# A change to a kernel

A Trainium2 kernel in Tile. Each change is traced through the code before it is run; then its result is given, and at the end why.

## The inputs

From the reference program:

~~~python
kernel_name = 'mk_flamingo_gated_d4_seqx_r4_a2a067'
~~~

The reference program's inputs, by name, type and shape:

~~~text
x: float32 [16, 128, 256]
ctx_1024: float32 [16, 128, 256]
fside_Bx1xSxS2_0: float32 [16, 1, 128, 128]
mask_BxSxS2_bk0: bool [16, 128, 128]
mask_BxS2_bk0: bool [16, 128]
g_xattn: float32 [4]
g_ffn: float32 [4]
L0_xattn_Wq: float32 [256, 256]
L0_xattn_bq: float32 [256]
L0_xattn_Wk: float32 [256, 256]
L0_xattn_bk: float32 [256]
L0_xattn_Wv: float32 [256, 256]
L0_xattn_bv: float32 [256]
L0_xattn_Wo: float32 [256, 256]
L0_xattn_bo: float32 [256]
L0_ffn_router_w: float32 [8, 256]
L0_ffn_gate_w: float32 [8, 704, 256]
L0_ffn_up_w: float32 [8, 704, 256]
L0_ffn_down_w: float32 [8, 256, 704]
L1_xattn_Wq: float32 [256, 256]
L1_xattn_bq: float32 [256]
L1_xattn_Wk: float32 [256, 256]
L1_xattn_bk: float32 [256]
L1_xattn_Wv: float32 [256, 256]
L1_xattn_bv: float32 [256]
L1_xattn_Wout: float32 [256, 256]
L1_xattn_bout: float32 [256]
L1_ffn_gate_w: float32 [8, 256]
L1_ffn_gate_bias: float32 [8]
L1_ffn_w1: float32 [8, 512, 256]
L1_ffn_w2: float32 [8, 256, 512]
L1_ffn_w3: float32 [8, 512, 256]
L1_ffn_sw1: float32 [512, 256]
L1_ffn_sw2: float32 [256, 512]
L1_ffn_sw3: float32 [512, 256]
L2_xattn_Wq: float32 [256, 256]
L2_xattn_bq: float32 [256]
L2_xattn_Wk: float32 [256, 256]
L2_xattn_bk: float32 [256]
L2_xattn_Wv: float32 [256, 256]
L2_xattn_bv: float32 [256]
L2_xattn_Wo: float32 [256, 256]
L2_xattn_bo: float32 [256]
L2_ffn_phi_w: float32 [2048, 256]
L2_ffn_phi_b: float32 [2048]
L2_ffn_expert_w: float32 [64, 256, 256]
L2_ffn_expert_b: float32 [64, 256]
L3_xattn_W_Q: float32 [256, 1024]
L3_xattn_W_K: float32 [256, 1024]
L3_xattn_W_V: float32 [256, 1024]
L3_xattn_W_O: float32 [1024, 256]
L3_ffn_Wq: float32 [256, 512]
L3_ffn_bq: float32 [512]
L3_ffn_bn_gamma: float32 [64]
L3_ffn_bn_beta: float32 [64]
L3_ffn_sub_key0: float32 [32, 32]
L3_ffn_sub_key1: float32 [32, 32]
L3_ffn_expert_down: float32 [256, 256]
L3_ffn_expert_up: float32 [256, 256]
~~~

## The kernel

This version passes the check below. Parts that the changes do not touch are left out, as marked.

~~~python
from contextlib import ExitStack
import numpy as np
import concourse.bacc as bacc
import concourse.bass as bass
import concourse.tile as tile
from concourse import mybir
from concourse._compat import with_exitstack
from concourse.bass_utils import run_bass_kernel_spmd
from concourse.masks import make_identity
F32 = mybir.dt.float32
I32 = mybir.dt.int32
BF16 = mybir.dt.bfloat16
AF = mybir.ActivationFunctionType
ALU = mybir.AluOpType
AX = mybir.AxisListType
P = 128
B, S, D = 16, 128, 256
NH = 16
NG, GT = 4, 512
ENGINES = {mybir.EngineType.PE, mybir.EngineType.Activation, mybir.EngineType.DVE, mybir.EngineType.Pool}
HUGE = 2.0 ** 100
SENT = -1.0e30
FOUND = 1.0e30
WSLOT = 4352
NBLK0 = B * S // P + 7
NBLK1 = 2 * B * S // P + 7
FEW0 = B * S // P + 4
FEW1 = 2 * B * S // P + 4
@with_exitstack
def flamingo_gated(ctx: ExitStack, tc: tile.TileContext, a, out):
    nc = tc.nc
    const = ctx.enter_context(tc.tile_pool(name="const", bufs=1))
    resid = ctx.enter_context(tc.tile_pool(name="resid", bufs=1))
    xtp = ctx.enter_context(tc.tile_pool(name="xtp", bufs=4))
    wp = ctx.enter_context(tc.tile_pool(name="wp", bufs=4))
    small = ctx.enter_context(tc.tile_pool(name="small", bufs=6))
    row = ctx.enter_context(tc.tile_pool(name="row", bufs=4))
    psum = ctx.enter_context(tc.tile_pool(name="psum", bufs=8, space=bass.MemoryType.PSUM))
    def bank(name):
        return psum.tile([P, 512], F32, tag="ps", name=name)
    def broadcast(ap, n):
        return ap.rearrange("(o n) -> o n", o=1).to_broadcast([P, n])
    xb = [resid.tile([P, D], F32, tag=f"x{b}", name=f"x{b}") for b in range(B)]
    def load_x(b):
        nc.sync.dma_start(out=xb[b], in_=a["x"][b])
    for b in range(2):
        load_x(b)
    gates = const.tile([P, 8], F32, name="gates")
# ... lines 49 to 51 left out
    def gate_x(layer):
        return gates[:, layer : layer + 1]
    def gate_f(layer):
        return gates[:, 4 + layer : 5 + layer]
    ident = const.tile([P, P], F32, name="ident")
    make_identity(nc, ident)
    nhalf = const.tile([P, 1], F32, name="nhalf")
    nc.gpsimd.memset(nhalf, -0.5)
    ones = const.tile([P, P], F32, name="ones")
    nc.gpsimd.memset(ones, 1.0)
    before = const.tile([P, P], F32, name="before")
# ... lines 63 to 65 left out
    def counting(n, step, name):
        i = const.tile([P, n], I32, name=f"{name}i")
        nc.gpsimd.iota(i, pattern=[[step, n]], base=0, channel_multiplier=0)
        f = const.tile([P, n], F32, name=name)
        nc.vector.tensor_copy(f, i)
        return f
    count = counting(P, 1, "count")
    steps = counting(16, P, "steps")
    tiles = counting(2 * B, P, "tiles")
    parti = const.tile([P, 1], I32, name="parti")
    nc.gpsimd.iota(parti, pattern=[[0, 1]], base=0, channel_multiplier=1)
    part = const.tile([P, 1], F32, name="part")
    nc.vector.tensor_copy(part, parti)
    pari = const.tile([P, 1], I32, name="pari")
    nc.vector.tensor_scalar(pari, parti, 4, 1, ALU.arith_shift_right, ALU.bitwise_and)
    parity = const.tile([P, 2], F32, name="parity")
    nc.vector.tensor_copy(parity[:, 1:2], pari)
    nc.vector.tensor_scalar(parity[:, 0:1], parity[:, 1:2], -1.0, 1.0, ALU.mult, ALU.add)
    part1 = const.tile([P, 1], F32, name="part1")
    nc.vector.tensor_scalar(part1, part, 1.0, None, ALU.add)
    sparei = const.tile([P, NBLK1], I32, name="sparei")
    nc.gpsimd.iota(sparei, pattern=[[P, NBLK1]], base=2 * B * S + 1, channel_multiplier=1)
    spare = const.tile([P, NBLK1], F32, name="spare")
# ... lines 89 to 92 left out
    def load_slot(src, cols, name, queue=nc.sync):
        t = wp.tile([P, WSLOT], F32, tag="w", name=name)
        queue.dma_start(out=t[:, 0:cols], in_=src)
        return t
    aw = {}
    def load_attention(layer):
        t = wp.tile([P, WSLOT], F32, tag="w", name=f"aw{layer}")
# ... lines 100 to 123 left out
        for n, at in enumerate((3600, 0)):
# ... lines 125 to 136 left out
    ctxp = ctx.enter_context(tc.tile_pool(name="ctxp", bufs=2))
    ctxT = {}
    def load_context(g):
        t = ctxp.tile([P, 2, GT], F32, tag="ctxT", name="ctxT")
        nc.sync.dma_start(out=t, in_=a["ctxT"][:, :, g * GT : (g + 1) * GT])
        ctxT[g] = t
# ... lines 143 to 147 left out
    def rsqrt(dst, src, eps):
        n = src.shape[-1]
        ve = small.tile([P, n], F32, tag=f"ve{n}", name="ve")
        nc.gpsimd.tensor_scalar(ve, src, eps, 1.0, ALU.add, ALU.mult)
        nc.gpsimd.tensor_tensor(dst, ve, nhalf.to_broadcast([P, n]), ALU.pow)
    def mean_rstd(src, eps=1e-5):
        st = small.tile([P, 6], F32, tag="st", name="st")
        nc.vector.bn_stats(out=st, in_=src)
        mv = small.tile([P, 2], F32, tag="mv", name="mv")
        nc.vector.bn_aggr(out=mv, in_=st)
        rs = small.tile([P, 1], F32, tag="rs", name="rs")
        rsqrt(rs, mv[:, 1:2], eps)
        return mv, rs
    def transposed(src, dst):
        pt = bank("pt")
        for c in range(2):
            nc.tensor.transpose(pt[:, c * P : (c + 1) * P], src[:, c * P : (c + 1) * P], ident)
        nc.scalar.copy(dst, pt[:, 0:256].rearrange("p (c t) -> p c t", c=2))
    class Norm:
        def __init__(self, into, keep=None, store=None):
            self.into, self.keep, self.store = into, keep, store
            self.known, self.rows = {}, {}
        def stats(self, b):
            self.known[b] = mean_rstd(xb[b])
        def apply(self, b):
            mv, rs = self.known.pop(b)
            xn = self.keep[b] if self.keep is not None else row.tile([P, D], F32, tag="xn", name="xn")
            nc.vector.tensor_scalar(xn, xb[b], mv[:, 0:1], rs, ALU.subtract, ALU.mult)
            if self.store is not None:
                nc.sync.dma_start(out=self.store[b * S : (b + 1) * S, :], in_=xn)
            self.rows[b] = xn
        def turn(self, b):
            transposed(self.rows.pop(b), self.into(b))
        def whole(self, b):
            self.stats(b)
            self.apply(b)
            self.turn(b)
    def in_groups(tiles, n, make):
        def into(b):
            if b % n == 0:
                tiles[b // n] = make()
            return tiles[b // n][:, :, b % n * S : (b % n + 1) * S]
        return into
    def add_gated(b, ps, gate):
        nc.vector.scalar_tensor_tensor(xb[b], ps, gate, xb[b], ALU.mult, ALU.add)
    def pipeline(n, *stages):
        for t in range(n + len(stages) - 1):
            for k, stage in enumerate(stages):
                if 0 <= t - k < n:
                    stage(t - k)
    def xattn64(layer, wqk, wvo, bias, after=()):
        G = 2
# ... lines 200 to 203 left out
        with ExitStack() as es:
            gp = es.enter_context(tc.tile_pool(name=f"qkv{layer}", bufs=2))
            ap = es.enter_context(tc.tile_pool(name=f"att{layer}", bufs=2))
            kTs, qTs, vs, xnTs, probs, oTs = {}, {}, {}, {}, {}, {}
            def keys(g, c):
                if c == 0:
                    if g + 1 < NG:
                        load_context(g + 1)
                    kTs[g] = wp.tile([P, WSLOT], F32, tag="w", name="kT")[:, 0:4096].rearrange("p (c t) -> p c t", c=8)
                pk = bank("pk")
                for k in range(2):
                    nc.tensor.matmul(
                        pk, lhsT=wk[:, k, c * P : (c + 1) * P], rhs=ctxT[g][:, k, :], start=(k == 0), stop=(k == 1)
                    )
                nc.scalar.copy(kTs[g][:, c, :], pk)
            def queries(g, c):
                if c == 0:
                    qTs[g] = gp.tile([P, 8, gt], F32, tag="qT", name="qT")
                pq = bank("pq")
                for i in range(2):
                    for k in range(2):
                        nc.tensor.matmul(
                            pq[:, i * gt : (i + 1) * gt], lhsT=wq[:, k, (c + i) * P : (c + i + 1) * P],
                            rhs=xnTs[g][:, k, :], start=(k == 0), stop=(k == 1),
                        )
                nc.scalar.copy(qTs[g][:, c : c + 2, :], pq.rearrange("p (c t) -> p c t", c=2))
            def value_rows(b, n):
                if n == 0:
                    vs[b] = gp.tile([P, NH * 64], F32, tag="v", name="v", bufs=3)
                pv = bank("pv")
                for k in range(2):
                    nc.tensor.matmul(
                        pv, lhsT=ctxT[b // 4][:, k, b % 4 * S : (b % 4 + 1) * S], rhs=wv[:, k, n * 512 : (n + 1) * 512],
                        start=(k == 0), stop=(k == 1),
                    )
                nc.vector.tensor_copy(vs[b][:, n * 512 : (n + 1) * 512], pv)
            norm = Norm(in_groups(xnTs, G, lambda: gp.tile([P, 2, gt], F32, tag="xqT", name="xqT"))).whole
            def scores(b, half):
# ... lines 242 to 254 left out
                for j in range(2):
                    e = ap.tile([P, 4, S], F32, tag="e", name="e", bufs=8)
# ... lines 257 to 259 left out
                    mx = small.tile([P, 4], F32, tag="mx", name="mx")
# ... lines 261 to 264 left out
            def normalise(b):
                for e in probs[b][1].values():
                    rec = small.tile([P, 4], F32, tag="rec", name="rec")
                    nc.vector.tensor_reduce(rec, e, AX.X, ALU.add)
                    nc.vector.reciprocal(rec, rec)
                    nc.gpsimd.tensor_tensor(e, e, rec.unsqueeze(2).to_broadcast([P, 4, S]), ALU.mult)
            def turn(b, half):
                tiles = probs[b][1]
                for j in range(2):
                    e = tiles[half, j]
                    pe = bank("pe")
                    for c in range(4):
                        nc.tensor.transpose(pe[:, c * P : (c + 1) * P], e[:, c, :], ident)
                    eT = ap.tile([P, 4, S], F32, tag="eT", name="eT", bufs=6)
                    nc.scalar.copy(eT, pe.rearrange("p (c q) -> p c q", c=4))
                    tiles[half, j] = eT
            def values(b, half):
                if half == 0:
                    oTs[b] = ap.tile([P, 8, S], F32, tag="oT", name="oT")
# ... lines 284 to 293 left out
            def output(b):
                oT = oTs.pop(b)
                po = bank("po")
                for k in range(8):
                    nc.tensor.matmul(po[:, 0:D], lhsT=oT[:, k, :], rhs=wo[:, k, :], start=(k == 0), stop=(k == 7))
                add_gated(b, po[:, 0:D], gate_x(layer))
            for t in range(B + 7 + len(after)):
                for half in range(2):
# ... lines 302 to 309 left out
                    if 0 <= t - 3 < B:
                        value_rows(t - 3, half)
                    if half == 0 and t < B:
                        norm(t)
                    if 0 <= t - 5 < B:
# ... lines 315 to 322 left out
    def xattn16(layer, bias=None, after=None, joining=None):
        w = aw[layer]
        G = 2
        gt = G * S
        after, logits, choose = after
        with ExitStack() as es:
            gp = es.enter_context(tc.tile_pool(name=f"qkv{layer}", bufs=2))
            ap = es.enter_context(tc.tile_pool(name=f"att{layer}", bufs=2))
            wq, wk, wo, bq, bk, tgbo = (w[k] for k in ("wq", "wk", "wo", "bq", "bk", "tgbo"))
            vbuf = []
            for n in range(3):
                v = gp.tile([P, 8, 48], F32, tag=f"v{n}", name="v", bufs=1)
# ... lines 335 to 337 left out
            def keys(g):
                b = g * G
                cT = ctxT[b // 4][:, :, b % 4 * S : (b % 4 + G) * S]
                kT = gp.tile([P, 2, 2, gt], F32, tag="kT", name="kT", bufs=3)
# ... lines 342 to 355 left out
            def value_rows(b):
# ... lines 357 to 366 left out
                )
                if b % 4 == 3 and (b // 4 + 2 <= NG or layer < 2):
                    load_context((b // 4 + 2) % NG)
            def queries(g):
                qT = gp.tile([P, 2, gt], F32, tag="qT", name="qT")
# ... lines 372 to 384 left out
            def fetch(b):
                src, picks, _ = joining
                joined[b] = []
                for i in range(picks):
                    y = gp.tile([P, D], F32, tag=f"got{i}", name=f"got{i}", bufs=4)
                    r0 = (i * B + b) * S
                    nc.sync.dma_start(out=y, in_=src[r0 : r0 + S, :])
                    joined[b].append(y)
            def join(b):
                if b + 3 < B:
                    fetch(b + 3)
                for i, y in enumerate(joined.pop(b)):
                    add_gated(b, y, joining[2](i, b))
            norm = Norm(in_groups(xnTs, G, lambda: gp.tile([P, 2, gt], F32, tag="xqT", name="xqT")))
            def output_bias(b):
                nc.gpsimd.tensor_tensor(xb[b], xb[b], tgbo, ALU.add)
            def scores(b):
# ... lines 402 to 411 left out
                mx = small.tile([P, NH], F32, tag="mx16", name="mx", bufs=3)
                scored[b] = [], mx
                for j in range(4):
                    sc = banks[j].rearrange("p (c k) -> p c k", c=4)
                    if bias is None:
                        nc.vector.tensor_reduce(mx[:, 4 * j : 4 * j + 4], sc, AX.X, ALU.max, negate=True)
                    else:
                        e = ap.tile([P, 4, S], F32, tag="e", name="e", bufs=12)
# ... lines 420 to 427 left out
            def exps(b):
                tiles, mx = scored.pop(b)
                sums[b] = small.tile([P, NH], F32, tag="sums", name="sums", bufs=3)
                probs[b] = []
                for j, sc in enumerate(tiles):
                    e = sc
                    if bias is None:
                        e = ap.tile([P, 4, S], F32, tag="e", name="e", bufs=8)
# ... lines 436 to 442 left out
            def normalise(b):
                rec = sums.pop(b)
                nc.vector.reciprocal(rec, rec)
                if bias is not None:
                    nc.vector.tensor_scalar(rec, rec, added.pop(b)[1], None, ALU.mult)
                for j, e in enumerate(probs[b]):
                    r = rec[:, 4 * j : 4 * j + 4].unsqueeze(2).to_broadcast([P, 4, S])
                    nc.gpsimd.tensor_tensor(e, e, r, ALU.mult)
            def turn(b):
                for j, e in enumerate(probs[b]):
                    pe = bank("pe")
                    for c in range(4):
                        nc.tensor.transpose(pe[:, c * P : (c + 1) * P], e[:, c, :], ident)
                    eT = ap.tile([P, 4, S], F32, tag="eT", name="eT", bufs=8)
                    if bias is None and j % 2 == 0:
                        nc.vector.tensor_copy(eT, pe.rearrange("p (c q) -> p c q", c=4))
                    else:
                        nc.scalar.copy(eT, pe.rearrange("p (c q) -> p c q", c=4))
                    probs[b][j] = eT
            def values(b):
# ... lines 463 to 472 left out
                oT = ap.tile([P, 2, S], F32, tag="oT", name="oT")
                nc.scalar.copy(oT, av[:, 0:256].rearrange("p (c t) -> p c t", c=2))
                heads[b] = oT
            def output(b):
                oT = heads.pop(b)
                outs[b] = bank("po")
                for k in range(2):
                    nc.tensor.matmul(outs[b][:, 0:D], lhsT=oT[:, k, :], rhs=wo[:, k, :], start=(k == 0), stop=(k == 1))
            def add(b):
                add_gated(b, outs.pop(b)[:, 0:D], gate_x(layer))
            added = {}
            bias_load = bias_make = None
            if bias is not None:
                bias_load, make = bias
                def bias_make(b):
                    added[b] = make(b)
            sign = 1.0 if bias is None else -1.0
            if joining is not None:
                for b in range(3):
                    fetch(b)
            stages = (
# ... lines 494 to 496 left out
                (7, add),
                (0, join if joining is not None else None),
                (0, norm.stats),
                (7, after.stats),
# ... lines 501 to 514 left out
            with tc.manual_schedule(engines=ENGINES):
                for t in range(-1, B + 9):
                    for lag, stage in stages:
                        if stage == value_rows:
                            if t % 2 and (t + 1) // 2 < B // G:
                                keys((t + 1) // 2)
                            if t % 2 == 0 and 0 < t // 2 <= B // G:
                                queries(t // 2 - 1)
                        if stage is not None and 0 <= t - lag < B:
                            stage(t - lag)
    def norm_stage(keep=None):
        xnT = {}
        return Norm(in_groups(xnT, 4, lambda: xtp.tile([P, 2, GT], F32, tag="xnT", name="xnT")), keep), xnT
    def pick_mask(pool, vals, best, k, mask):
        top = pool.tile([P, 8], F32, tag="top", name="top")
        nc.vector.memset(top, SENT)
        nc.vector.tensor_copy(top[:, 0:k], best[:, 0:k])
        rep = pool.tile([P, 16], F32, tag="rep", name="rep")
        nc.vector.match_replace(out=rep, in_to_replace=top, in_values=vals, imm_value=FOUND)
        nc.vector.tensor_scalar(mask, rep[:, 0:8], FOUND, None, ALU.is_equal)
    class Routing:
        def __init__(self, layer, pool, npicks, nblk, wr):
            self.layer, self.pool, self.nblk, self.wr = layer, pool, nblk, wr
            self.masks = [pool.tile([P, B, 8], F32, tag=f"mask{i}", name=f"mask{i}") for i in range(npicks)]
            self.all = self.masks[0]
            if npicks > 1:
                self.all = pool.tile([P, B, 8], F32, name="maskall")
            self.cum = pool.tile([P, B + 1, 8], F32, name="cum")
            nc.gpsimd.memset(self.cum[:, 0, :], 0.0)
        def logits(self, b, xT):
            pr = bank("pr")
            for k in range(2):
                nc.tensor.matmul(pr[:, 0:8], lhsT=xT[:, k, :], rhs=self.wr[:, k, :], start=(k == 0), stop=(k == 1))
            return pr[:, 0:8]
        def choose(self, b, vals):
            best = self.pool.tile([P, 8], F32, tag="best", name="best", bufs=2)
            nc.vector.max(out=best, in_=vals)
            pick_mask(self.pool, vals, best, 1, self.masks[0][:, b, :])
            if len(self.masks) > 1:
                pick_mask(self.pool, vals, best, 2, self.all[:, b, :])
                nc.vector.tensor_tensor(self.masks[1][:, b, :], self.all[:, b, :], self.masks[0][:, b, :], ALU.subtract)
            nc.vector.tensor_tensor(self.cum[:, b + 1, :], self.cum[:, b, :], self.all[:, b, :], ALU.add)
        def solve(self):
            nblk, cum = self.nblk, self.cum
            with tc.tile_pool(name=f"solve{self.layer}", bufs=1) as pool:
                self.fill(pool, nblk, cum)
        def fill(self, pool, nblk, cum):
            pn = bank("pn")
# ... lines 563 to 571 left out
            over = pool.tile([P, 8, 16], F32, name="over")
            ends = []
            for i in range(4):
                t = pool.tile([P, 16], F32, tag=f"ends{i}", name=f"ends{i}")
# ... lines 576 to 587 left out
            place = pool.tile([P, B, 8], F32, name="place")
# ... lines 589 to 593 left out
            at = pool.tile([P, n, B], F32, name="at")
            for i, m in enumerate(self.masks):
                own = pool.tile([P, B, 8], F32, tag="own", name="own")
                nc.vector.tensor_tensor(own, place, m, ALU.mult)
                nc.vector.tensor_reduce(at[:, i, :], own, AX.X, ALU.add)
            ati = pool.tile([P, n * B], I32, name="ati")
            nc.vector.tensor_copy(ati, at.rearrange("p n b -> p (n b)"))
            blki = pool.tile([P, n * B], I32, name="blki")
            nc.vector.tensor_scalar(blki, ati, 7, None, ALU.arith_shift_right)
            rowi = pool.tile([P, n * B], I32, name="rowi")
            nc.vector.tensor_scalar(rowi, ati, P - 1, None, ALU.bitwise_and)
            blk = pool.tile([P, n * B], F32, name="blk")
            nc.vector.tensor_copy(blk, blki)
            row = pool.tile([P, n * B], F32, name="row")
            nc.vector.tensor_copy(row, rowi)
            inblk = pool.tile([P, n * B, nblk], F32, name="inblk")
            nc.vector.tensor_tensor(
                inblk, blk.unsqueeze(2).to_broadcast([P, n * B, nblk]),
                count[:, 0:nblk].unsqueeze(1).to_broadcast([P, n * B, nblk]), ALU.is_equal,
            )
            high = pool.tile([P, n * B, nblk], BF16, name="high")
            nc.vector.tensor_tensor(
                high, inblk, tiles[:, 0 : n * B].unsqueeze(2).to_broadcast([P, n * B, nblk]), ALU.mult
            )
            low = pool.tile([P, n * B, nblk], BF16, name="low")
            nc.vector.tensor_scalar(low, inblk, part1, None, ALU.mult)
            found = bank("found")
            for i in range(n * B):
                hot = pool.tile([P, P], BF16, tag="hot", name="hot", bufs=4)
                nc.vector.tensor_scalar(hot, count, row[:, i : i + 1], None, ALU.is_equal)
                for k, t in enumerate((high, low)):
                    nc.tensor.matmul(
                        found[:, 0:nblk], lhsT=hot, rhs=t[:, i, :],
                        start=(i == 0 and k == 0), stop=(i == n * B - 1 and k == 1),
                    )
            tok = pool.tile([P, nblk], I32, name="tok")
            nc.vector.tensor_scalar(tok, found[:, 0:nblk], -1.0, None, ALU.add)
            self.source = self.pool.tile([P, nblk], I32, name="source")
            nc.vector.tensor_scalar(self.source, tok, B * S - 1, None, ALU.bitwise_and)
            idle = pool.tile([P, nblk], F32, name="idle")
            nc.vector.scalar_tensor_tensor(idle, found[:, 0:nblk], 0.0, spare[:, 0:nblk], ALU.is_equal, ALU.mult)
            self.target = self.pool.tile([P, nblk], I32, name="target")
            nc.vector.tensor_tensor(self.target, tok, idle, ALU.add)
            past = pool.tile([P, nblk, 8], F32, name="past")
            nc.vector.tensor_tensor(
                past, end[:, 8:16].unsqueeze(1).to_broadcast([P, nblk, 8]),
                count[:, 0:nblk].unsqueeze(2).to_broadcast([P, nblk, 8]), ALU.is_le,
            )
            expert = pool.tile([P, nblk], F32, name="expert")
            nc.vector.tensor_reduce(expert, past, AX.X, ALU.add)
            nc.vector.tensor_scalar(expert, expert, 7.0, float(P), ALU.min, ALU.mult)
            self.rows = self.pool.tile([P, nblk], I32, name="rows")
            nc.vector.tensor_scalar(self.rows, expert, part, None, ALU.add)
            self.used = self.pool.tile([P, 1], I32, name="used")
            nc.vector.tensor_copy(self.used, end[:, 15:16])
    def sorted_experts(routing, src, inter, few, lead=None):
        layer, nblk = routing.layer, routing.nblk
        nic = (inter + P - 1) // P
        width = 4 * inter + nic * D
        table = src.rearrange("e p c -> (e p) c")
        cuts = [(i0, min(256, inter - i0)) for i0 in range(0, inter, 256)]
        with ExitStack() as es:
            mp = es.enter_context(tc.tile_pool(name=f"moe{layer}", bufs=2))
            weights, tokens, hidden, hiddenT = {}, {}, {}, {}
            def fetch(out, of, rows, j):
                nc.gpsimd.indirect_dma_start(
                    out=out, out_offset=None, in_=of,
                    in_offset=bass.IndirectOffsetOnAxis(ap=rows[:, j : j + 1], axis=0),
                )
            def load(j):
                load_weights(j)
                load_tokens(j)
            def load_weights(j):
                w = wp.tile([P, WSLOT], F32, tag="w", name=f"we{layer}")
                fetch(w[:, 0:width], table, routing.rows, j)
                weights[j] = w
            def load_tokens(j):
                xr = mp.tile([P, D], F32, tag="xr", name="xr", bufs=5)
                fetch(xr, normed[layer], routing.source, j)
                tokens[j] = xr
            def turn_tokens(j):
                xT = mp.tile([P, 2, P], F32, tag="xT", name="xT")
                transposed(tokens[j], xT)
                tokens[j] = xT
            def gate_up(j, cut):
                i0, m = cut
                wgu = weights[j][:, 0 : 4 * inter].rearrange("p (g c i) -> p c g i", g=2, c=2)
                if i0 == 0:
                    hidden[j] = mp.tile([P, inter], F32, tag="h", name="h")
                pg = bank("pg")
                for k in range(2):
                    nc.tensor.matmul(
                        pg[:, 0 : 2 * m].rearrange("p (g i) -> p g i", g=2), lhsT=tokens[j][:, k, :],
                        rhs=wgu[:, k, :, i0 : i0 + m], start=(k == 0), stop=(k == 1),
                    )
                sg = mp.tile([P, 256], F32, tag="sg", name="sg", bufs=3)
                nc.scalar.activation(sg[:, 0:m], pg[:, 0:m], AF.Silu)
                nc.vector.tensor_tensor(hidden[j][:, i0 : i0 + m], sg[:, 0:m], pg[:, m : 2 * m], ALU.mult)
            def turn_hidden(j):
                h = hidden.pop(j)
                hT = mp.tile([P, nic, P], F32, tag="hT", name="hT")
                for c0 in range(0, nic, 4):
# ... lines 696 to 704 left out
                    if full < n:
                        nc.vector.tensor_copy(hT[0:m, c0 + full, :], pt[0:m, full * P : n * P])
                hiddenT[j] = hT
            def down(j):
                wd = weights.pop(j)[:, 4 * inter : width].rearrange("p (c d) -> p c d", c=nic)
                hT = hiddenT.pop(j)
                pd = bank("pd")
                for ic in range(nic):
                    m = min(P, inter - ic * P)
                    nc.tensor.matmul(
                        pd[:, 0:D], lhsT=hT[0:m, ic, :], rhs=wd[0:m, ic, :], start=(ic == 0), stop=(ic == nic - 1)
                    )
                y = mp.tile([P, D], F32, tag="y", name="y", bufs=3)
                nc.vector.tensor_copy(y, pd[:, 0:D])
                i = nc.gpsimd.indirect_dma_start(
                    out=results[layer], in_=y, in_offset=None,
                    out_offset=bass.IndirectOffsetOnAxis(ap=routing.target[:, j : j + 1], axis=0),
                )
                tc.declare_no_dep(i.ins, group=f"results{layer}", reason="each row of results is written once")
                tc.add_to_no_dep_group(f"results{layer}", i.ins)
            def blocks(first, last, ahead):
                for t in range(first - 1, last + 1):
                    if ahead == 3 and first + 3 <= t + 3 < last:
                        load(t + 3)
                    if first <= t < last:
                        gate_up(t, cuts[0])
                    if first <= t - 1 < last:
                        turn_hidden(t - 1)
                    if first <= t + 1 < last:
                        turn_tokens(t + 1)
                    if first <= t < last:
                        for cut in cuts[1:]:
                            gate_up(t, cut)
                    if first <= t - 1 < last:
                        down(t - 1)
                    if ahead == 2 and first + 2 <= t + 1 < last:
                        load_weights(t + 1)
            for j in range(1):
                load(j)
            if lead is not None:
                lead()
            used = nc.values_load(routing.used[0:1, 0:1], min_val=1, max_val=nblk, skip_runtime_bounds_check_because="x")
            with tc.If(used > few):
                for j in range(few, nblk):
                    if j < few + 2:
                        load_weights(j)
                    load_tokens(j)
                blocks(few, nblk, 2)
            for j in range(1,3): load(j)
            blocks(0, few, 3)
    def shared_expert(t, inter, xnT, gate):
        nic = inter // P
        wgu = t[:, 0 : 4 * inter].rearrange("p (g c i) -> p g c i", g=2, c=2)
        wd = t[:, 4 * inter : 4 * inter + nic * D].rearrange("p (c d) -> p c d", c=nic)
        with tc.tile_pool(name="shared", bufs=2) as mp:
            hTs = {}
            def gate_up(g):
                hTs[g] = mp.tile([P, nic, GT], F32, tag="hT", name="hT")
                for ic in range(nic):
                    ps = [bank("pg"), bank("pu")]
                    for i in range(2):
                        for k in range(2):
                            nc.tensor.matmul(
                                ps[i], lhsT=wgu[:, i, k, ic * P : (ic + 1) * P], rhs=xnT[g][:, k, :],
                                start=(k == 0), stop=(k == 1),
                            )
                    sg = mp.tile([P, GT], F32, tag="sg", name="sg", bufs=3)
                    nc.scalar.activation(sg, ps[0], AF.Silu)
                    nc.vector.tensor_tensor(hTs[g][:, ic, :], sg, ps[1], ALU.mult)
            def down(g):
                hT = hTs.pop(g)
                for i in range(4):
                    pd = bank("pd")
                    for ic in range(nic):
                        nc.tensor.matmul(
                            pd[:, 0:D], lhsT=hT[:, ic, i * S : (i + 1) * S], rhs=wd[:, ic, :],
                            start=(ic == 0), stop=(ic == nic - 1),
                        )
                    add_gated(4 * g + i, pd[:, 0:D], gate)
            pipeline(NG, gate_up, down)
    def attention_ffn0():
        with tc.tile_pool(name="r0", bufs=1) as rp:
            wr = rp.tile([P, 2, 8], F32, name="wr0")
            nc.sync.dma_start(out=wr, in_=a["rw0"])
            routing = Routing(0, rp, 1, NBLK0, wr)
            vals = [rp.tile([P, 16], F32, tag=f"lg{i}", name=f"lg{i}") for i in range(2)]
# ... lines 791 to 793 left out
            def into(b):
                turned[b] = rp.tile([P, 2, P], F32, tag="rT", name="rT", bufs=2)
                return turned[b]
            def logits(b):
                nc.vector.tensor_copy(vals[b % 2][:, 0:8], routing.logits(b, turned.pop(b)))
            def choose(b):
                routing.choose(b, vals[b % 2])
            attention0((Norm(into, store=normed[0]), logits, choose))
            routing.solve()
            sorted_experts(routing, a["we0"], 704, FEW0)
        return results[0], 1, lambda i, b: gate_f(0)
    def attention_ffn1(joining):
        with tc.tile_pool(name="r1", bufs=1) as rp:
            wr = rp.tile([P, 2, 8], F32, name="wr1")
            nc.sync.dma_start(out=wr, in_=a["rw1"])
            gb = rp.tile([P, 8], F32, name="gb1")
            nc.sync.dma_start(out=gb, in_=broadcast(a["gb1"], 8))
            routing = Routing(1, rp, 2, NBLK1, wr)
            vals = [rp.tile([P, 16], F32, tag=f"lg{i}", name=f"lg{i}") for i in range(2)]
            for t in vals:
                nc.gpsimd.memset(t, SENT)
            weights = [const.tile([P, B], F32, tag=f"wt{i}", name=f"wt{i}") for i in range(2)]
            xnT = {}
            into = in_groups(xnT, 4, lambda: xtp.tile([P, 2, GT], F32, tag="xnT", name="xnT"))
            known = {}
            def logits(b):
                pr = routing.logits(b, xnT[b // 4][:, :, b % 4 * S : (b % 4 + 1) * S])
                red = small.tile([P, 1], F32, tag="red1", name="red")
                nc.vector.tensor_reduce(red, pr, AX.X, ALU.max, negate=True)
                lg = small.tile([P, 8], F32, tag="lg1", name="lg")
                tot = small.tile([P, 1], F32, tag="tot1", name="tot")
                nc.scalar.activation(lg, pr, AF.Exp, bias=red, accum_out=tot)
                known[b] = lg, tot
            def choose(b):
                lg, tot = known.pop(b)
                nc.vector.reciprocal(tot, tot)
                nc.vector.scalar_tensor_tensor(vals[b % 2][:, 0:8], lg, tot, gb, ALU.mult, ALU.add)
                nc.vector.tensor_tensor(tot, tot, gate_f(1), ALU.mult)
                routing.choose(b, vals[b % 2])
                for t, m in zip(weights, routing.masks):
                    own = small.tile([P, 8], F32, tag="own1", name="own")
                    nc.vector.scalar_tensor_tensor(own, lg, tot, m[:, b, :], ALU.mult, ALU.mult)
                    nc.vector.tensor_reduce(t[:, b : b + 1], own, AX.X, ALU.add)
# ... lines 837 to 839 left out
            def shared():
                shared_expert(ws, 512, xnT, gate_f(1))
            sorted_experts(routing, a["we1"][0:8], 512, FEW1, shared)
        return results[1], 2, lambda i, b: weights[i][:, b : b + 1]
    def attention_ffn2(joining):
        with ExitStack() as es:
            kept = es.enter_context(ExitStack())
            kp = kept.enter_context(tc.tile_pool(name="keep", bufs=1))
            keep = [kp.tile([P, D], F32, tag=f"k{b}", name=f"k{b}") for b in range(B)]
            norm, xnT = norm_stage(keep)
            attention2((norm, None, None), joining)
            yp = es.enter_context(tc.tile_pool(name="soft", bufs=1))
            pb = yp.tile([P, 2048], F32, name="phib")
            nc.sync.dma_start(out=pb, in_=broadcast(a["phib"], 2048))
            phi = load_slot(a["phi"], 4096, "phi")[:, 0:4096].rearrange("p (c n) -> p c n", c=2)
            yt = [yp.tile([P, 2, D], F32, tag=f"yt{c}", name=f"yt{c}") for c in range(8)]
            top = yp.tile([P, B, 2, 32], F32, name="top")
            xtT, ews, ebs, xs, xsT = {}, {}, {}, {}, {}
            def load_experts(n):
                ews[n] = load_slot(a["ew2"][n], 4096, f"ew{n}")[:, 0:4096].rearrange("p (e c d) -> p e c d", e=8, c=2)
            def slots_norm(n, dp):
                for m in range(0 if n == 0 else n + 2, min(8, n + 3)):
                    load_experts(m)
                ebs[n] = dp.tile([P, 2, D], F32, tag="eb", name="eb", bufs=2)
# ... lines 864 to 875 left out
                t = dp.tile([P, 2, D], F32, tag="xs", name="xs", bufs=2)
                nc.vector.tensor_scalar(t, pt.rearrange("p (i d) -> p i d", i=2), -33000.0, 65000.0, ALU.max, ALU.min)
                mv = small.tile([P, 2, 2], F32, tag="mv2", name="mv2")
                for i in range(2):
                    st = small.tile([P, 6], F32, tag="st", name="st")
                    nc.vector.bn_stats(out=st, in_=t[:, i, :])
                    nc.vector.bn_aggr(out=mv[:, i, :], in_=st)
                rs = small.tile([P, 2], F32, tag="rs2", name="rs2")
                rsqrt(rs, mv[:, :, 1], 1e-5)
                nm = small.tile([P, 2], F32, tag="nm2", name="nm2")
# ... lines 886 to 889 left out
            def slots_turn(n, dp):
                x = xs.pop(n)
                pt = bank("pt")
                for i in range(2):
                    for k in range(2):
                        c = 2 * i + k
                        nc.tensor.transpose(pt[:, c * P : (c + 1) * P], x[:, i, k * P : (k + 1) * P], ident)
                t = dp.tile([P, 4, P], F32, tag="xsT", name="xsT", bufs=2)
                nc.scalar.copy(t, pt.rearrange("p (c t) -> p c t", c=4))
                xsT[n] = t
            def slots_expert(n, dp):
                t = xsT.pop(n)
                py = bank("py")
                for i in range(2):
                    for k in range(2):
                        for j in range(4):
                            nc.tensor.matmul(
                                py[32 * j : 32 * (j + 1), i * D : (i + 1) * D],
                                lhsT=t[:, 2 * i + k, 32 * j : 32 * (j + 1)],
                                rhs=ews[n][:, 4 * i + j, k, :], start=(k == 0), stop=(k == 1),
                            )
                nc.vector.tensor_tensor(yt[n], py.rearrange("p (i d) -> p i d", i=2), ebs.pop(n), ALU.add)
            slots = (slots_norm, slots_turn, slots_expert)
            cws = {}
            def fetch(n):
                cw = wp.tile([P, WSLOT], F32, tag="w", name="cw")[:, 0:4096].rearrange("p (i m) -> p i m", i=2)
                nc.sync.dma_start(out=cw, in_=spill[2 * n : 2 * n + 2].rearrange("i p m -> p i m"))
                for i in range(2):
                    cws[2 * n + i] = cw[:, i, :]
            with ExitStack() as es2:
                dp = es2.enter_context(tc.tile_pool(name="disp", bufs=3))
                acc, ds = {}, {}
                def dispatch(u):
                    hf, b = divmod(u, B)
                    lg = dp.tile([P, 1024], F32, tag="lg", name="lg", bufs=2)
# ... lines 925 to 935 left out
                    red = dp.tile([P, 32], F32, tag="red", name="red")
                    nc.vector.tensor_reduce(red, lv, AX.X, ALU.max)
                    d = dp.tile([P, 1024], F32, tag="d", name="d")
# ... lines 939 to 942 left out
                    tot = dp.tile([P, 32], F32, tag="tot", name="tot")
# ... lines 944 to 947 left out
                def gather(u):
# ... lines 949 to 958 left out
                    if b == B - 1:
                        xtT[hf] = dp.tile([P, 2, 1024], F32, tag="xtT", name="xtT", bufs=1)
# ... lines 961 to 973 left out
            with tc.tile_pool(name="comb", bufs=3) as cp:
                cTs, pos = {}, {}
                def combine(b):
                    cw = cws[b]
                    cv = cw.rearrange("t (n p) -> t n p", p=32)
                    red = cp.tile([P, 32], F32, tag="red", name="red")
# ... lines 980 to 984 left out
                    tot = cp.tile([P, 32], F32, tag="tot", name="tot")
# ... lines 986 to 988 left out
                def turn(u):
                    b, q = divmod(u, 4)
                    pt = bank("pt")
                    for c in range(4):
                        nc.tensor.transpose(
                            pt[:, c * P : (c + 1) * P], cws[b][:, (4 * q + c) * P : (4 * q + c + 1) * P], ident
                        )
                    cTs[u] = cp.tile([P, 4, S], F32, tag="cT", name="cT", bufs=5)
                    nc.scalar.copy(cTs[u], pt.rearrange("p (c t) -> p c t", c=4))
                def spread(u):
                    b, q = divmod(u, 4)
                    if q == 0:
                        pos[b] = bank("po")
                    cT = cTs.pop(u)
                    for c in range(4):
                        nc.tensor.matmul(
                            pos[b][:, 0:D], lhsT=cT[:, c, :], rhs=yt[2 * q + c // 2][:, c % 2, :],
                            start=(q == 0 and c == 0), stop=(q == 3 and c == 3),
                        )
                    if q == 3:
                        add_gated(b, pos.pop(b)[:, 0:D], gate_f(2))
# ... lines 1010 to 1012 left out
                for u in range(4 * B + 2):
                    b, q = divmod(u, 4)
                    if q == 0:
                        if b % 2 == 0 and b + 4 < B:
                            fetch(b // 2 + 2)
                        if b + 2 < B:
# ... lines 1019 to 1023 left out
    def attention_ffn3():
        norm, xnT = norm_stage()
        attention3(after=[norm.whole])
        with ExitStack() as es:
            kp = es.enter_context(tc.tile_pool(name="pk", bufs=1))
            pp = es.enter_context(tc.tile_pool(name="pw", bufs=2))
# ... lines 1030 to 1033 left out
            par = kp.tile([P, 6], F32, name="par")
            nc.sync.dma_start(out=par, in_=a["par3"])
            key = kp.tile([P, 32], F32, name="key")
            nc.sync.dma_start(out=key, in_=a["keys3"])
            havg = kp.tile([P, P], F32, name="havg")
# ... lines 1039 to 1044 left out
            blk = kp.tile([P, 4], F32, name="blk")
# ... lines 1046 to 1048 left out
            half = kp.tile([P, 1], F32, name="half")
            nc.gpsimd.memset(half, 0.5)
            def inv_norm(dst, sumsq, n):
                nc.gpsimd.tensor_tensor(dst, sumsq, half.to_broadcast([P, n]), ALU.pow)
                nc.vector.tensor_scalar(dst, dst, 1e-12, None, ALU.max)
                nc.vector.reciprocal(dst, dst)
            k2 = kp.tile([P, 32], F32, name="k2")
            nc.vector.tensor_tensor(k2, key, key, ALU.mult)
            kn = kp.tile([P, 1], F32, name="kn")
            nc.vector.tensor_reduce(kn, k2, AX.X, ALU.add)
            inv_norm(kn, kn, 1)
            kd = kp.tile([P, P], F32, name="kd")
# ... lines 1061 to 1064 left out
            kdT = kp.tile([P, P], F32, name="kdT")
# ... lines 1066 to 1068 left out
            stats = kp.tile([P, 4, NG, 6], F32, name="stats")
            qT = []
            for g in range(NG):
                q = kp.tile([P, 4, GT], F32, tag=f"q{g}", name=f"q{g}")
# ... lines 1073 to 1081 left out
            mv = kp.tile([P, 4, 2], F32, name="mv3")
# ... lines 1083 to 1085 left out
            for b in range(B):
# ... lines 1087 to 1092 left out
                t = kp.tile([P, D], F32, tag=f"eh{b}", name="eh")
                nc.scalar.activation(t, pe[:, 0:D], AF.Gelu)
                eh.append(t)
            def head_mean(dst, src):
                s = kp.tile([P, 1], F32, tag="hs", name="hs")
                nc.vector.tensor_reduce(s, src, AX.X, ALU.add)
                pm = bank("pm")
                nc.tensor.matmul(pm[:, 0:1], lhsT=havg, rhs=s, start=True, stop=True)
                nc.vector.tensor_copy(dst, pm[:, 0:1])
            mean = kp.tile([P, 1], F32, name="mean")
            head_mean(mean, mv[:, :, 0])
            dev = kp.tile([P, 4], F32, name="dev")
# ... lines 1105 to 1107 left out
            var = kp.tile([P, 1], F32, name="var")
            head_mean(var, dev)
            gain = kp.tile([P, 1], F32, name="gain")
            rsqrt(gain, var, 1e-5)
            nc.vector.tensor_tensor(gain, gain, par[:, 4:5], ALU.mult)
            shift = kp.tile([P, 1], F32, name="shift")
            nc.vector.tensor_tensor(shift, mean, gain, ALU.mult)
            nc.vector.tensor_tensor(shift, par[:, 5:6], shift, ALU.subtract)
            scored = [kp.tile([P, 16, 36], F32, tag=f"sc{i}", name=f"sc{i}") for i in range(3)]
# ... lines 1117 to 1119 left out
            def score(b):
                q = qT[b // 4][:, :, (b % 4) * S : (b % 4 + 1) * S]
                both = ctxp.tile([P, 2, 4, S], F32, tag="ctxT", name="both")
# ... lines 1123 to 1128 left out
                rn = pp.tile([P, 16], F32, tag="rn", name="rn", bufs=3)
# ... lines 1130 to 1138 left out
            def pick(b):
                rn, sc = norms.pop(b), raw.pop(b)
                nc.vector.reciprocal(rn, rn)
                w = pp.tile([P, 16, 32], F32, tag="wgt", name="wgt", bufs=3)
                for h in range(16):
                    nc.scalar.activation(w[:, h, :], sc[:, h, 0:32], AF.Exp, scale=rn[:, h : h + 1])
                best = pp.tile([P, 16, 8], F32, tag="best", name="best")
# ... lines 1146 to 1148 left out
                rep = pp.tile([P, 16, 36], F32, tag="rep", name="rep", bufs=1)
# ... lines 1150 to 1154 left out
                tot = pp.tile([P, 16], F32, tag="tot", name="tot")
# ... lines 1156 to 1159 left out
                both = pp.tile([P, 8], F32, tag="both", name="both")
                nc.vector.tensor_tensor(both, tv[:, :, 0], tv[:, :, 1], ALU.mult)
                w0 = pp.tile([P, 8, 8], F32, tag="w0", name="w0")
                nc.vector.tensor_tensor(w0, wv[:, :, 0, 0:8], both.unsqueeze(2).to_broadcast([P, 8, 8]), ALU.mult)
                far = pp.tile([P, 8], F32, tag="far", name="far")
                nc.vector.tensor_reduce(far, wv[:, :, 0, 8:32], AX.X, ALU.add)
                nc.vector.tensor_tensor(far, far, tv[:, :, 0], ALU.mult)
                rest = pp.tile([P, 1], F32, tag="rest", name="rest", bufs=3)
                nc.vector.tensor_reduce(rest, far, AX.X, ALU.add)
                pr = pp.tile([P, 8, 8, 32], F32, tag="pr", name="pr")
# ... lines 1170 to 1174 left out
            def mix(b):
                pr, rest = picked.pop(b)
                we = bank("we")
                for h in range(8):
                    nc.tensor.matmul(
                        we[:, 0:D], lhsT=ident, rhs=pr[:, h].rearrange("p i k -> p (i k)"), start=(h == 0), stop=(h == 7)
                    )
                    if h == 0:
                        nc.tensor.matmul(we[:, D - 1 : D], lhsT=ident, rhs=rest, start=False, stop=False)
                ew = pp.tile([P, D], F32, tag="ew", name="ew")
                nc.vector.tensor_tensor(ew, eh[b], we[:, 0:D], ALU.mult)
                mixed[b] = ew
            def apply(b):
                eT = pp.tile([P, 2, P], F32, tag="eT", name="eT")
                transposed(mixed.pop(b), eT)
                po = bank("po")
                for k in range(2):
                    nc.tensor.matmul(po[:, 0:D], lhsT=eT[:, k, :], rhs=wu[:, k, :], start=(k == 0), stop=(k == 1))
                add_gated(b, po[:, 0:D], gate_f(3))
                nc.sync.dma_start(out=out[b], in_=xb[b])
# ... lines 1195 to 1203 left out
    def attention1(after, joining):
        load_attention(1)
        with tc.tile_pool(name="rel", bufs=3) as rp:
            loaded = {}
            def load(b):
                m = rp.tile([P, S], a["mask"].dtype, tag="m", name="m")
                nc.sync.dma_start(out=m, in_=a["mask"][b])
                r = rp.tile([P, S], F32, tag="r", name="r")
                nc.sync.dma_start(out=r, in_=a["rel"][b])
                loaded[b] = m, r
            def make(b):
                m, r = loaded.pop(b)
                mf = rp.tile([P, S], F32, tag="mf", name="mf")
                nc.gpsimd.tensor_scalar(mf, m, -1.0, HUGE, ALU.add, ALU.mult)
                f = rp.tile([P, 1], F32, tag="f", name="f")
                nc.vector.tensor_reduce(f, mf, AX.X, ALU.max)
                nc.vector.tensor_scalar(f, f, -1.0, None, ALU.is_ge)
                nc.vector.scalar_tensor_tensor(r, r, 0.25, mf, ALU.mult, ALU.add)
                return r, f
            xattn16(1, (load, make), after, joining)
    def attention3(after):
        wa = load_slot(a["wqk3"], 4096, "wqk3", nc.gpsimd)
        wb = load_slot(a["wvo3"], 4096, "wvo3", nc.gpsimd)
        with tc.tile_pool(name="kpm", bufs=1) as rp:
            m = rp.tile([P, B, S], a["mask_k"].dtype, name="mk")
            nc.sync.dma_start(out=m, in_=a["mask_k"].unsqueeze(0).to_broadcast([P, B, S]))
            def bias(b):
                mf = rp.tile([P, S], F32, tag="mf", name="mf", bufs=2)
                nc.vector.tensor_scalar(mf, m[:, b, :], -HUGE, None, ALU.mult)
                return mf
            xattn64(3, wa, wb, bias, after)
    def attention0(after):
        xattn16(0, after=after)
    def attention2(after, joining):
        load_attention(2)
        xattn16(2, after=after, joining=joining)
    attention_ffn2(attention_ffn1(attention_ffn0()))
    attention_ffn3()
def _rows(w, c):
    n = w.shape[-1]
    return w.reshape(*w.shape[:-2], c, P, n).swapaxes(-3, -2).reshape(*w.shape[:-2], P, c * n)
def _head_slots(w):
    o = np.zeros((*w.shape[:-1], NH, 32), w.dtype)
    o[..., 0:16] = w.reshape(*w.shape[:-1], NH, 16)
    return o.reshape(*w.shape[:-1], NH * 32)
def _attention(wq, bq, wk, bk, wv, wo):
    return np.concatenate(
        [
            _rows(_head_slots(wq), 2), _rows(_head_slots(wk), 2), _rows(wv, 2), _rows(_head_slots(wo.T).T, 4),
            _head_slots(bq).reshape(4, P).T, _head_slots(bk).reshape(4, P).T,
        ],
        axis=-1,
    )
def _experts(gate, up, down):
    inter = gate.shape[1]
    nic = -(-inter // P)
    d = np.zeros((down.shape[0], nic * P, down.shape[1]), down.dtype)
    d[:, :inter] = down.swapaxes(1, 2)
    return np.concatenate([_rows(gate.swapaxes(1, 2), 2), _rows(up.swapaxes(1, 2), 2), _rows(d, nic)], axis=-1)
def layout(i):
# ... lines 1264 to 1267 left out
    arrays = dict(
# ... lines 1269 to 1271 left out
        ctxT=i["ctx_1024"].reshape(B * S, 2, P).transpose(2, 1, 0),
# ... lines 1273 to 1298 left out
        par3=np.concatenate(
            [
                i["L3_ffn_bq"].reshape(4, P).T,
                np.tile(i["L3_ffn_bn_gamma"], 2)[:, None], np.tile(i["L3_ffn_bn_beta"], 2)[:, None],
# ... lines 1303 to 1308 left out
def kernel(**inputs):
    arrays = {f"in_{k}": v for k, v in layout(inputs).items()}
    nc = bacc.Bacc("TRN2", target_bir_lowering=False, num_devices=1)
    args = {
        k[3:]: nc.dram_tensor(k, v.shape, mybir.dt.from_np(v.dtype), kind="ExternalInput").ap()
        for k, v in arrays.items()
    }
    out = nc.dram_tensor("out_x", (B, S, D), F32, kind="ExternalOutput").ap()
    with tile.TileContext(nc) as tc:
        flamingo_gated(tc, args, out)
    r = run_bass_kernel_spmd(nc, [arrays], core_ids=[0])
    return r.results[0]["out_x"]
~~~

## The check

Each version is built for the chip and then run in the instruction-level simulator with its race detector on. The run must end, and the outputs must be finite and agree with the reference within bounds. A version can fail by a data race, a semaphore race, a deadlock, NaN or inf, wrong values, a read of memory that it has not written, or a refusal by the build. The simulator fills memory that was never written with NaN and refuses most reads of bytes that still belong to an earlier tile. Tile gives a tile its slot at its first write; tiles of one tag take their slots in the order in which the code first writes them, while other ready work may be reordered; a deadlock over slots is found when the kernel is built.

## Change 1, to the kernel above

~~~diff
--- before.py
+++ after.py
@@ -24,8 +24,8 @@
 WSLOT = 4352
 NBLK0 = B * S // P + 7
 NBLK1 = 2 * B * S // P + 7
-FEW0 = B * S // P + 4
-FEW1 = 2 * B * S // P + 4
+FEW0 = B * S // P + 2
+FEW1 = 2 * B * S // P + 2
 @with_exitstack
 def flamingo_gated(ctx: ExitStack, tc: tile.TileContext, a, out):
     nc = tc.nc
@@ -654,7 +654,7 @@
         cuts = [(i0, min(256, inter - i0)) for i0 in range(0, inter, 256)]
         with ExitStack() as es:
             mp = es.enter_context(tc.tile_pool(name=f"moe{layer}", bufs=2))
-            weights, tokens, hidden, hiddenT = {}, {}, {}, {}
+            weights, again, tokens, hidden, hiddenT = {}, {}, {}, {}, {}
             def fetch(out, of, rows, j):
                 nc.gpsimd.indirect_dma_start(
                     out=out, out_offset=None, in_=of,
@@ -664,11 +664,13 @@
                 load_weights(j)
                 load_tokens(j)
             def load_weights(j):
-                w = wp.tile([P, WSLOT], F32, tag="w", name=f"we{layer}")
+                w = again.get(j)
+                if w is None:
+                    w = wp.tile([P, WSLOT], F32, tag="w", name=f"we{layer}")
                 fetch(w[:, 0:width], table, routing.rows, j)
                 weights[j] = w
             def load_tokens(j):
-                xr = mp.tile([P, D], F32, tag="xr", name="xr", bufs=5)
+                xr = mp.tile([P, D], F32, tag="xr", name="xr", bufs=7)
                 fetch(xr, normed[layer], routing.source, j)
                 tokens[j] = xr
             def turn_tokens(j):
@@ -737,20 +739,23 @@
                             gate_up(t, cut)
                     if first <= t - 1 < last:
                         down(t - 1)
-                    if ahead == 2 and first + 2 <= t + 1 < last:
-                        load_weights(t + 1)
-            for j in range(1):
+                    if ahead < 3 and first + 2 <= t + 2 - 1 < last:
+                        load_weights(t + 2 - 1)
+            for j in range(4 - 2):
                 load(j)
             if lead is not None:
                 lead()
             used = nc.values_load(routing.used[0:1, 0:1], min_val=1, max_val=nblk, skip_runtime_bounds_check_because="x")
             with tc.If(used > few):
                 for j in range(few, nblk):
-                    if j < few + 2:
-                        load_weights(j)
                     load_tokens(j)
+                for j in range(few, few + 2):
+                    load_weights(j)
+                for j in range(few, nblk - 2):
+                    again[j + 2] = weights[few + (j - few) % 2]
                 blocks(few, nblk, 2)
-            for j in range(1,3): load(j)
+            for j in range(4 - 2, 3):
+                load(j)
             blocks(0, few, 3)
     def shared_expert(t, inter, xnT, gate):
         nic = inter // P
~~~

### Trace

1. The diff, hunk by hunk.
 - FEW0 goes 20 to 18 and FEW1 goes 36 to 34. NBLK0=23 and NBLK1=39 stay.
 - A dict `again` is added in `sorted_experts`.
 - `load_weights(j)` takes its tile from `again.get(j)`, else a fresh tile of tag "w" (4 slots of 17408 B).
 - Tag "xr" goes from 5 to 7 slots of 1024 B.
 - The late load in `blocks` has the guard `ahead < 3` and index `t + 2 - 1`.
 - `load(0)` and `load(1)` now stand before the `If`.
 - Inside the `If`, all token loads come first, then two weight loads, then three entries of `again`.
 - After the `If`, only `load(2)` remains.

2. Constants and coverage. The `If` covers blocks 18..22 in layer 0 and 34..38 in layer 1, five each. The main call covers 0..17 or 0..33. The guard is `used > few`. If used is 18 or less, blocks 0..17 hold every assigned row. If it is more, the body handles all remaining blocks up to nblk-1. The value comes from `end[:, 15:16]`, partly filled on unseen lines that are unchanged. Sums of eight rounded-up expert counts fit 16+7=23 and 32+7=39, as the constants say. Coverage holds on either branch.

3. Does skipping or taking the body leave rows of results wrong? Each block scatters through `routing.target[:, j : j + 1]`. For an idle row `tok` is -1 and `idle` is 4097+128j+p, giving the row 4096+128j+p, distinct for each j and p. Splitting the blocks differently does not change any target. The no-dependence group for results still has rows that are written once.

4. Arithmetic of the late load in the `If`, first=18, last=23. The guard is `20 <= t + 1 < 23`, so t=19, 20, 21 load weights 20, 21, 22. Weights 18 and 19 are loaded up front, so each of the five has exactly one load. For the call with ahead=3, `ahead < 3` is false. There, `first + 3 <= t + 3 < last` loads 3..17, with 0, 1 before the `If` and 2 after it. All of 0..17 are loaded once.

5. What does `again` hold? When the loop runs, `weights` has keys 0, 1, 18, 19. For j=18, 19, 20 it sets again[20]=weights[18], again[21]=weights[19], again[22]=weights[18]. It stores tiles, so the later `weights.pop(j)` in `down` does not disturb it. In layer 1 it is again[36]=w34, again[37]=w35, again[38]=w34. No key below few is present, so `load(2)` and later loads get fresh tiles.

6. Is a reused tile overwritten while still read? Trip t=19: `gate_up(19)` reads w19, `turn_hidden(18)`, `turn_tokens(20)`, the remaining cuts of 19, `down(18)` reads w18, then `load_weights(20)` writes w18. Trip t=20: `gate_up(20)` reads the new w18 contents, `down(19)` reads w19, `load_weights(21)` writes w19. Trip t=21: `gate_up(21)` reads w19, `down(20)` reads w18, then `load_weights(22)` writes w18. Trip t=22: `gate_up(22)`, then `down(21)`. Trip t=23: `down(22)` reads w18. In program order every write follows the last reader of the old block and precedes the first reader of the new. Since the same tile object is accessed, Tile's access history records the WAR on the matmuls, the WAW on the earlier DMA, and the RAW of the next `gate_up`. The Trainium skill warns that two DMAs are not ordered by their queue and that a completion semaphore is needed; here the matmul readers sit between the two DMAs and dependency waits are generated for them.

7. Slots of "w". Before the `If`: w0, w1, both read only after it. In the `If`: w18, w19. That is four of four, and blocks 20..22 take no further slot. Could a fifth live tile block w18 for ever? In layer 1 the shared weights `ws` also hold a slot, so w35 may need that slot. Its readers are in `shared_expert`, issued by `lead()` before the `If`; their release depends on nothing inside the body. The load of `ws` is on an unprinted line. Attention weights of that layer have been read by then, and the next `load_attention(2)` comes in `attention2`, later. The wait can be met.

8. After the `If`, `load(2)` takes w18's or w19's slot, whose accessors all ended in the body. At t=0, `load(3)` takes the fourth. At t=1, `load(4)` needs w0's slot, released by `down(0)`, which is written later in the same trip. Does Pool hang? `down(0)`'s matmuls need hT from PE, ScalarE or VectorE, and weights already fetched; Pool's own scatter of y comes after the load and the matmuls do not need it. The y tag has three slots. No cycle forms.

9. Slots of "xr". Two before and five in the body make seven of seven, so no token load waits on a `turn_tokens` written behind it. `load(2)` then needs a slot freed by `turn_tokens(18)` in the body, already past. In the main loop tokens run three ahead, under seven. Tags xT, h and hT rotate over two slots in trips with one block of lag, and every release precedes the third use.

10. Does each read find written bytes? xr is filled entirely by its gather. w columns 0:4352 (4·704+6·256) or 0:3072 (4·512+4·256) are fully rewritten by each `fetch`, so a reused tile carries no stale part that is read. `tokens[j]` for 18..22 are set before `turn_tokens(18)` at t=17. `weights[18]` exists before `gate_up(18)`. The row indices are built in `fill` for all nblk columns.

11. Space grows by 2048 B per partition in the moe pool. The large holders near it (wp 68 KiB, resid 16, xtp 16, ctxp 8, row 4, moe about 27 in layer 0, and shared about 22 in layer 1 beside a smaller moe) leave tens of KiB of the 208. No operand changes kind: the same gathers run on Pool into SBUF.

12. Weighing. More blocks now lie in the conditional body, which the data may enter for the first time, but that body repeats the main body's operations. The riskiest new access is the gather of block 20 into w18 after `down(18)`. It is closed by `w = again.get(j)` giving the same tile, whose readers are tracked, and by the load standing after `down(t - 1)`. Nothing traced leads to a failure, so the forecast is a pass, with some residue from unprinted lines holding "w" slots.

Verdict before the run: it passes the check (chance of passing: 88 in 100).

### Result

The version passed the check.

## Why change 1 passed

A near version deadlocked:

~~~text
DeadlockException: Deadlock detected!
Tile ctxT_4639 (needed by I-4640, InstDMACopy from kernel.py::141) is waiting for a slot of tag 'ctxT' (without tag= or offset=, a tile's tag is its name) of pool 'ctxp' (bufs=2); all of that tag's slots are held by ctxT_1788, ctxT_2326.
Tile xr_2805 (needed by I-2804, BassTileConditionalBlock from kernel.py::749) is waiting for a slot of tag 'xr' (without tag= or offset=, a tile's tag is its name) of pool 'moe0' (bufs=5); only 2 of that tag's slots are held (by xr_2785, xr_2793), but this control-flow block can't start until as many are free as its body uses.
[cut]
~~~

From that version to this one:

~~~diff
--- before.py
+++ after.py
@@ -671,5 +671,5 @@
                 weights[j] = w
             def load_tokens(j):
-                xr = mp.tile([P, D], F32, tag="xr", name="xr", bufs=5)
+                xr = mp.tile([P, D], F32, tag="xr", name="xr", bufs=7)
                 fetch(xr, normed[layer], routing.source, j)
                 tokens[j] = xr
~~~

The easiest place to break was the set of slots open when `with tc.If(used > few):` begins. `for j in range(4 - 2):` leaves two "xr" tiles loaded, and their readers are in `blocks(0, few, 3)`, after the block. With `FEW0 = B * S // P + 2` the body covers 23 - 18 = 5 blocks, each with one `load_tokens`. That makes 2 + 5 = 7, exactly `bufs=7`.

The near version differs only in `bufs=5`. Its message says two slots are held, by xr_2785 and xr_2793, and that the block "can't start until as many are free as its body uses". Three were free and five were needed, and the two held tiles could be freed only by code behind the block. The ctxT wait in the same message is likely a consequence. The rule comes from the message.

The same count closes "w": w0 and w1 are held, and the body first writes only two new tiles, because `w = again.get(j)` reuses them for the last three blocks. That is 4 of 4. In layer 1 the shared weights' readers come in `lead()`, before the block.

The starting kernel passed because its body had 23 - 20 = 3 blocks: 1 + 3 = 4 "xr" tiles of 5, and 1 + 3 = 4 "w" tiles of 4.

On a chip. No chip run of this version is shown, and a pass in the simulator leaves that open.

The trace in hindsight. The forecast was right. Step 9 decided it: "Two before and five in the body make seven of seven" recounts correctly, and step 7's "four of four" for "w" does too. Step 9 argued from single token loads waiting on later readers; the message adds that the whole block waits for its slots at entry, which leads to the same total. Step 12 named the gather of block 20 into w18 as the riskiest access, while the near run failed on the "xr" count. Step 7 rested partly on the unprinted load of `ws`, and step 2 on unprinted lines of `fill`; the pass settles both doubts for the simulated inputs. Whether the data entered the conditional body is not shown.

When a change widens a Tile conditional body or preloads tiles before it, take each tag that has tiles still held at entry that the body does not use and whose last readers come after the block, add those tiles to all the tiles of that tag that the body uses, and compare the sum with `bufs`.
